# Last batch: first row tile's mean and variance computed on the scalar engine, with new tile order on the vector engine and one more warm-up matmul

A Trainium2 kernel in raw Bass, reviewed for correctness before it was run.

## The reference

~~~python
import numpy as np
import jax
import jax.numpy as jnp
def _softmax(x, axis=-1):
    return jax.nn.softmax(x, axis=axis)
def _gelu(x):
    return jax.nn.gelu(x, approximate=True)
def _silu(x):
    return jax.nn.silu(x)
def _sigmoid(x):
    return jax.nn.sigmoid(x)
def _layernorm(x, axis=-1, eps=1e-05):
    m = jnp.mean(x, axis=axis, keepdims=True)
    v = jnp.var(x, axis=axis, keepdims=True)
    return (x - m) / jnp.sqrt(v + eps)
def _scatter_add(tgt, idx, src, axis=0):
    return tgt.at[idx].add(src)
def _segment_sum(src, seg, n):
    return jax.ops.segment_sum(src, seg, n)
kernel_name = 'mk_cond_seq_d1_seqx_r2_a484a7'
def setup_inputs(seed: int=0):
    np.random.seed(seed)
    _w = jnp.asarray
    def _rec_inputs():
        import jax
        import jax.numpy as jnp
        _rk = jax.random.key(seed)
        x = -7.109e-05 + 0.9999 * jax.random.normal(jax.random.fold_in(_rk, 1), (16, 512, 512), jnp.float32)
        _lenS = 512 - jax.random.randint(jax.random.fold_in(_rk, 7), (16,), 0, max(1, 512 // 4) + 1, jnp.int32)
        _lenS2 = 512 - jax.random.randint(jax.random.fold_in(_rk, 8), (16,), 0, max(1, 512 // 4) + 1, jnp.int32)
        itok_B_0_2 = jax.random.randint(jax.random.fold_in(_rk, 11), (16,), 0, 3, jnp.int32)
        return (x, itok_B_0_2)
    x, itok_B_0_2 = _rec_inputs()
    def _L0_cond_setup():
        import jax, jax.numpy as jnp
        import numpy as np
        H = 512
        EPS = 1e-05
        def _gelu(x):
            return jax.nn.gelu(x, approximate=False)
        key = jax.random.key(seed)
        ks = jax.random.split(key, 16)
        s = 1.0 / np.sqrt(H)
        inp = {'x': jax.random.normal(ks[0], (64, 512, H), dtype=jnp.float32), 'condition': jax.random.randint(ks[1], (64,), 0, 3), 'w1_nr': jax.random.normal(ks[2], (H, H), dtype=jnp.float32) * s, 'b1_nr': jnp.zeros((H,), dtype=jnp.float32), 'w2_nr': jax.random.normal(ks[3], (H, H), dtype=jnp.float32) * s, 'b2_nr': jnp.zeros((H,), dtype=jnp.float32), 'w1_tsr': jax.random.normal(ks[4], (H, H), dtype=jnp.float32) * s, 'b1_tsr': jnp.zeros((H,), dtype=jnp.float32), 'w2_tsr': jax.random.normal(ks[5], (H, H), dtype=jnp.float32) * s, 'b2_tsr': jnp.zeros((H,), dtype=jnp.float32), 'w1_sr': jax.random.normal(ks[6], (H, 2 * H), dtype=jnp.float32) * s, 'b1_sr': jnp.zeros((2 * H,), dtype=jnp.float32), 'w2_sr': jax.random.normal(ks[7], (2 * H, H), dtype=jnp.float32) * (1.0 / np.sqrt(2 * H)), 'b2_sr': jnp.zeros((H,), dtype=jnp.float32), 'w3_sr': jax.random.normal(ks[8], (H, H), dtype=jnp.float32) * s, 'b3_sr': jnp.zeros((H,), dtype=jnp.float32), 'gamma': jnp.ones((H,), dtype=jnp.float32), 'beta': jnp.zeros((H,), dtype=jnp.float32)}
        return inp
    _L0_cond_all = _L0_cond_setup()
    _L0_cond_in = {k: v for k, v in _L0_cond_all.items() if k in ('w1_nr', 'b1_nr', 'w2_nr', 'b2_nr', 'w1_tsr', 'b1_tsr', 'w2_tsr', 'b2_tsr', 'w1_sr', 'b1_sr', 'w2_sr', 'b2_sr', 'w3_sr', 'b3_sr', 'gamma', 'beta')}
    del _L0_cond_all
    return {'x': x, 'itok_B_0_2': itok_B_0_2, 'L0_cond_w1_nr': _L0_cond_in['w1_nr'], 'L0_cond_b1_nr': _L0_cond_in['b1_nr'], 'L0_cond_w2_nr': _L0_cond_in['w2_nr'], 'L0_cond_b2_nr': _L0_cond_in['b2_nr'], 'L0_cond_w1_tsr': _L0_cond_in['w1_tsr'], 'L0_cond_b1_tsr': _L0_cond_in['b1_tsr'], 'L0_cond_w2_tsr': _L0_cond_in['w2_tsr'], 'L0_cond_b2_tsr': _L0_cond_in['b2_tsr'], 'L0_cond_w1_sr': _L0_cond_in['w1_sr'], 'L0_cond_b1_sr': _L0_cond_in['b1_sr'], 'L0_cond_w2_sr': _L0_cond_in['w2_sr'], 'L0_cond_b2_sr': _L0_cond_in['b2_sr'], 'L0_cond_w3_sr': _L0_cond_in['w3_sr'], 'L0_cond_b3_sr': _L0_cond_in['b3_sr'], 'L0_cond_gamma': _L0_cond_in['gamma'], 'L0_cond_beta': _L0_cond_in['beta']}
def reference(x, itok_B_0_2, L0_cond_w1_nr, L0_cond_b1_nr, L0_cond_w2_nr, L0_cond_b2_nr, L0_cond_w1_tsr, L0_cond_b1_tsr, L0_cond_w2_tsr, L0_cond_b2_tsr, L0_cond_w1_sr, L0_cond_b1_sr, L0_cond_w2_sr, L0_cond_b2_sr, L0_cond_w3_sr, L0_cond_b3_sr, L0_cond_gamma, L0_cond_beta):
    import jax
    import jax.numpy as jnp
    def _L0_cond_ref(x, condition, w1_nr, b1_nr, w2_nr, b2_nr, w1_tsr, b1_tsr, w2_tsr, b2_tsr, w1_sr, b1_sr, w2_sr, b2_sr, w3_sr, b3_sr, gamma, beta):
        import jax, jax.numpy as jnp
        import numpy as np
        H = 512
        EPS = 1e-05
        def _gelu(x):
            return jax.nn.gelu(x, approximate=False)
        out_nr = _gelu(jnp.einsum('bth,hk->btk', x, w1_nr) + b1_nr)
        out_nr = jnp.einsum('bth,hk->btk', out_nr, w2_nr) + b2_nr
        out_tsr = _gelu(jnp.einsum('bth,hk->btk', x, w1_tsr) + b1_tsr)
        out_tsr = jnp.einsum('bth,hk->btk', out_tsr, w2_tsr) + b2_tsr
        h = _gelu(jnp.einsum('bth,hk->btk', x, w1_sr) + b1_sr)
        h = _gelu(jnp.einsum('bth,hk->btk', h, w2_sr) + b2_sr)
        out_sr = jnp.einsum('bth,hk->btk', h, w3_sr) + b3_sr
        c = condition[:, None, None]
        out = jnp.where(c == 0, out_nr, jnp.where(c == 1, out_tsr, jnp.where(c == 2, out_sr, jnp.zeros_like(x))))
        y = x + out
        mu = jnp.mean(y, axis=-1, keepdims=True)
        var = jnp.mean((y - mu) ** 2, axis=-1, keepdims=True)
        return (y - mu) * jax.lax.rsqrt(var + EPS) * gamma + beta
    x = _L0_cond_ref(x, itok_B_0_2, L0_cond_w1_nr, L0_cond_b1_nr, L0_cond_w2_nr, L0_cond_b2_nr, L0_cond_w1_tsr, L0_cond_b1_tsr, L0_cond_w2_tsr, L0_cond_b2_tsr, L0_cond_w1_sr, L0_cond_b1_sr, L0_cond_w2_sr, L0_cond_b2_sr, L0_cond_w3_sr, L0_cond_b3_sr, L0_cond_gamma, L0_cond_beta)
    return x
_drawn_inputs = setup_inputs
def setup_inputs(seed=0):
    import zlib
    import numpy as np
    out = dict(_drawn_inputs(seed))
    spreads = {'L0_cond_b1_nr': (0.0, 0.1),
     'L0_cond_b2_nr': (0.0, 0.1),
     'L0_cond_b1_tsr': (0.0, 0.332),
     'L0_cond_b2_tsr': (0.0, 0.1),
     'L0_cond_b1_sr': (0.0, 0.319),
     'L0_cond_b2_sr': (0.0, 0.1),
     'L0_cond_b3_sr': (0.0, 0.1),
     'L0_cond_gamma': (1.0, 0.2),
     'L0_cond_beta': (0.0, 0.1)}
    factors = {}
    for name, (base, spread) in spreads.items():
        noise = np.random.default_rng([zlib.crc32(name.encode()), seed]).standard_normal(out[name].shape)
        drawn = base * np.exp(spread * noise) if base else spread * noise
        out[name] = jnp.asarray(drawn.astype(out[name].dtype))
    for name, factor in factors.items():
        out[name] = (out[name] * factor).astype(out[name].dtype)
    return out
~~~

## The kernel before

This version passed the check below.

~~~python
from contextlib import ExitStack
import concourse.bass as bass
from concourse import mybir
P = 128
NBATCH = 16
T = 512
H = 512
HC = H // P
TT = T // P
EPS = 1e-5
NR, TSR, SR, NONE = 0, 1, 2, 3
W1, W2, W3 = {NR: 0, SR: 8, TSR: 28}, {NR: 4, SR: 16, TSR: 32}, {SR: 24}
N_WCHUNK = 36
PAIRS = {"nr": (0, 4), "sr1": (4, 4), "sr2": (8, 4), "sr3": (12, 2), "tsr": (14, 4)}
B1, B2 = {NR: 0, TSR: 4, SR: 8}, {SR: 16}
N_BCOL = 20
R_GAMMA, R_BETA, N_ROW = 3, 4, 5
POOL_FIRST = [("sr1", 0), ("sr1", 1)]
POOL_SR = [("sr2", 0), ("sr1", 2), ("sr1", 3), ("sr2", 1), ("sr2", 2), ("sr2", 3), ("sr3", 0), ("sr3", 1)]
POOL_TSR = [("tsr", n) for n in range(4)]
POOL_ALL = POOL_SR + POOL_TSR
ORDER = ([(0, 0), (0, 1), (1, 0), (1, 1), (2, 0), (3, 0), (2, 1), (3, 1)] +
         [(j, t) for t in (2, 3) for j in range(4)])
ORDER_SR = [(j, t) for j in range(2) for t in range(TT)] + [(j, t) for t in range(TT) for j in (2, 3)]
FINISHED_BY_OTHERS_END = TT - 1
N_WARM, N_WARM_SHORT = 9, 3
def conditional_mlp(nc, x, x_t, cond, weights, bias_cols, rows, out):
    fp32, fp32r, i32 = mybir.dt.float32, mybir.dt.float32r, mybir.dt.int32
    ALU, ACT = mybir.AluOpType, mybir.ActivationFunctionType
    ctx = ExitStack()
    with ctx:
        def sb(name, shape, dt=fp32):
            return ctx.enter_context(nc.sbuf_tensor(name, shape, dt))
        def sem(name):
            return ctx.enter_context(nc.semaphore(name))
        w_place = (nc.sbuf_base + 31) // 32 * 32
        sb("w_slab", [P, N_WCHUNK, H])
        w_raw = nc.alloc_sbuf_tensor_at("w_raw", [P, N_WCHUNK, H], fp32, offset=w_place)
        w_lo = nc.alloc_sbuf_tensor_at("w_lo", [P, N_WCHUNK, H], fp32r, offset=w_place)
        w_hi = sb("w_hi", [P, N_WCHUNK, H], fp32r)
        stage = sb("stage", [P, 2, 2, T])
        x_hi = sb("x_hi", [P, HC, T], fp32r)
        x_lo = sb("x_lo", [P, HC, T], fp32r)
        g_hi = sb("g_hi", [P, 4, T], fp32r)
        g_lo = sb("g_lo", [P, 4, T], fp32r)
        y = sb("y", [P, TT, H])
        row = sb("row", [P, N_ROW, H])
        bcol = sb("bcol", [P, N_BCOL])
        cond_sb = sb("cond_sb", [1, NBATCH + 1], i32)
        bn = sb("bn", [P, TT, 6])
        mv = sb("mv", [P, TT, 2])
        var_eps = sb("var_eps", [P, TT])
        rstd = sb("rstd", [P, TT])
        power = sb("power", [P, TT])
        unused = sb("unused", [1, 1])
        bank = [ctx.enter_context(nc.psum_tensor(f"bank{i}", [P, 512], fp32)) for i in range(8)]
        g_hi32 = g_hi[:, :, :].bitcast(fp32)
        ones = nc.const_aps.tensor(1.0, [P, 512], mybir.dt.bfloat16)
        x_hi32 = x_hi[:, :, :].bitcast(fp32)
        w_hi32 = w_hi[:, :, :].bitcast(fp32)
        s_cond, s_pad = sem("s_cond"), sem("s_pad")
        s_const = sem("s_const")
        s_rows = sem("s_rows")
        s_power = sem("s_power")
        s_x_piece = [sem(f"s_x_piece{c}") for c in range(2)]
        s_w_piece = [sem(f"s_w_piece{c}") for c in range(2)]
        s_loaded = {(g, n): sem(f"s_loaded_{g}_{n}") for g, (_, count) in PAIRS.items()
                    for n in range(1 if g == "nr" else 0, count)}
        s_full = [sem(f"s_full{f}") for f in range(2)]
        s_stage = [sem(f"s_stage{f}") for f in range(2)]
        s_hi = sem("s_hi")
        s_first, s_first_w, s_nr = sem("s_first"), sem("s_first_w"), sem("s_nr")
        s_split = {g: sem(f"s_split_{g}") for g in ("sr1", "sr2", "sr3", "tsr")}
        s_x01, s_x23 = sem("s_x01"), sem("s_x23")
        s_h, s_g, s_gs = sem("s_h"), sem("s_g"), sem("s_gs")
        s_y, s_acc = sem("s_y"), sem("s_acc")
        s_row = [sem(f"s_x_row{t}") for t in range(TT)]
        s_xb, s_ev, s_bn, s_mv = sem("s_xb"), sem("s_ev"), sem("s_bn"), sem("s_mv")
        s_moments, s_eps, s_var = sem("s_moments"), sem("s_eps"), sem("s_var")
        s_own = sem("s_own")
        s_rstd, s_rstd_end = sem("s_rstd"), sem("s_rstd_end")
        s_v, s_v_end = sem("s_v"), sem("s_v_end")
        s_n = sem("s_n")
        s_fin, s_fin_end = sem("s_fin"), [sem(f"s_fin_end{h}") for h in range(2)]
        s_out = [sem(f"s_out{t}") for t in range(TT)]
        def take(eng, s, n=1):
            eng.wait_ge(s, n)
            eng.sem_inc(s, -n)
        def dispatch(eng, c, body):
            with eng.If_cmp(c, NR, "IS_EQ"):
                body(NR)
            with eng.Else():
                with eng.If_cmp(c, SR, "IS_EQ"):
                    body(SR)
                with eng.Else():
                    with eng.If_cmp(c, TSR, "IS_EQ"):
                        body(TSR)
                    with eng.Else():
                        body(NONE)
        def first_condition(eng):
            eng.wait_ge(s_cond, 16)
            eng.wait_ge(s_pad, 1)
            c = eng.alloc_register(f"condition_{eng.engine.name}")
            eng.reg_load(c, cond_sb[0:1, 0:1])
            return c
        def batch(eng, c, b, step):
            def read_next():
                nxt = cond_sb[0:1, b + 1:b + 2] if isinstance(b, int) else cond_sb[0:1, bass.ds(b + 1, 1)]
                eng.reg_load(c, nxt)
            dispatch(eng, c, lambda kind: step(kind, read_next))
        def n_hidden(kind):
            return {NR: 4, TSR: 4, SR: 8, NONE: 0}[kind]
        def hidden_bank(kind, j):
            if kind != SR:
                return j
            return (3, 2)[j] if j < 2 else 4 + (j - 2) % 4
        def pair(item):
            group, n = item
            first = 2 * (PAIRS[group][0] + n)
            return slice(first, first + 2)
        halves = [slice(0, H // 2), slice(H // 2, H)]
        out_end = [out.rearrange("b (p c) h -> b p c h", c=TT)[NBATCH - 1, :, TT - 1, h] for h in halves]
        y_end = [y[:, TT - 1, h] for h in halves]
        block = ctx.enter_context(nc.Block())
        @block.sync
        def _(eng):
            x_rows = x.rearrange("b (p c) h -> b p c h", c=TT)
            out_rows = out.rearrange("b (p c) h -> b p c h", c=TT)
            x_halves = x_t.rearrange("b f p n -> (b f) p n")
            def load_pair(item):
                group, n = item
                eng.dma_start(w_raw[:, pair(item), :], weights[PAIRS[group][0] + n].rearrange("p (c n) -> p c n", c=2)
                              ).then_inc(s_loaded[item], 16)
            def tile_of(dram, b, t):
                return dram[bass.ds(b, 1), :, t, :].rearrange("a p h -> p (a h)")
            def store(b, t):
                take(eng, s_fin)
                eng.dma_start(tile_of(out_rows, b, t), y[:, t, :]).then_inc(s_out[t], 16)
            def load_row(b, t):
                eng.dma_start(y[:, t, :], tile_of(x_rows, b, t)).then_inc(s_row[t], 16)
            def load_x(half, f):
                eng.dma_start(stage[:, f, :, :], half.rearrange("p (c n) -> p c n", c=2)).then_inc(s_full[f], 16)
            for c in range(2):
                n = slice(c * T, c * T + T)
                eng.dma_start(stage[:, 0, c, :], x_halves[0][:, n]).then_inc(s_x_piece[c], 16)
                eng.dma_start(w_raw[:, c, :], weights[0][:, n]).then_inc(s_w_piece[c], 16)
            load_x(x_halves[1], 1)
            load_pair(("nr", 1))
            eng.dma_start(bcol[:, :], bias_cols).then_inc(s_const, 16)
            for item in [("nr", 2), ("nr", 3)] + POOL_FIRST:
                load_pair(item)
            eng.dma_start(row[:, :, :].rearrange("p r h -> p (r h)"), rows.rearrange("r h -> (r h)").partition_broadcast(P)
                          ).then_inc(s_rows, 16)
            for f in range(2):
                take(eng, s_stage[f])
                load_x(x_halves[2 + f], f)
            for t in range(TT):
                load_row(0, t)
            landed = POOL_FIRST + POOL_ALL
            for item in POOL_ALL:
                eng.wait_ge(s_loaded[landed[landed.index(item) - 2]], 16)
                load_pair(item)
            def step(b, last=False):
                if not last:
                    for f in range(2):
                        take(eng, s_stage[f])
                        load_x(x_halves[bass.ds(b * 2 + (2 + f), 1), :, :].rearrange("a p n -> p (a n)"), f)
                def reload(t):
                    take(eng, s_out[t], 16)
                    load_row(b, t)
                for t in range(TT):
                    store(b - 1, t)
                    if t >= 2:
                        reload(t - 2)
                reload(2)
                reload(3)
            with eng.Fori(1, NBATCH - 1) as b:
                step(b)
            step(NBATCH - 1, True)
            for t in range(TT - 1):
                store(NBATCH - 1, t)
            take(eng, s_fin_end[0])
            eng.dma_start(out_end[0], y_end[0]).then_inc(s_out[TT - 1], 16)
            for t in range(TT):
                take(eng, s_out[t], 32 if t == TT - 1 else 16)
        @block.tensor
        def _(eng):
            def product(dst, a_hi, a_lo, b_hi, b_lo, first, final):
                eng.matmul(dst, a_hi, b_hi, start=first, stop=False)
                eng.matmul(dst, a_hi, b_lo, start=False, stop=False)
                return eng.matmul(dst, a_lo, b_hi, start=False, stop=final)
            def layer1(kind, j):
                dst, n = bank[hidden_bank(kind, j)][:, :], bass.ts(j % HC, P)
                for c in range(HC):
                    w = W1[kind] + HC * (j // HC) + c
                    if kind == SR and j == 0 and c % 2 == 0:
                        eng.wait_ge(s_split["sr1"], 1 + c // 2)
                    sums = product(dst, w_hi[:, w, n], w_lo[:, w, n], x_hi[:, c, :], x_lo[:, c, :], c == 0, c == HC - 1)
                sums.then_inc(s_h, 1)
            def layer2_sr(j, i):
                w, n = W2[SR] + j, bass.ts(i, P)
                return product(bank[i][:, :], w_hi[:, w, n], w_lo[:, w, n], g_hi[:, j % 4, :], g_lo[:, j % 4, :], j == 0, j == 7)
            def last_layer(w, order, claim):
                seen = 0
                for j, t in order:
                    if j == seen:
                        take(eng, s_gs)
                        seen += 1
                    if claim and j == 0:
                        take(eng, s_acc)
                    n = bass.ts(t, P)
                    sums = product(bank[4 + t][:, :], g_hi[:, j, n], g_lo[:, j, n], w_hi[:, w + j, :], w_lo[:, w + j, :],
                                   j == 0, j == HC - 1)
                    if j == HC - 1:
                        sums.then_inc(s_y, 1)
            def x_taken(f):
                eng.sem_inc(s_stage[f], 1)
            def part(j, c, which):
                dst, n, w = bank[j][:, :], bass.ts(j, P), W1[NR] + c
                a, b = (w_lo if which == 2 else w_hi), (x_lo if which == 1 else x_hi)
                return eng.matmul(dst, a[:, w, n], b[:, c, :], start=c == 0 and which == 0, stop=c == HC - 1 and which == 2)
            def step(kind, read_next):
                if kind == NR:
                    take(eng, s_x01, 1)
                    for c in range(2):
                        eng.wait_ge(s_first, c + 1)
                        eng.wait_ge(s_first_w, c + 1)
                        for which in range(3):
                            if which == 1:
                                if c == 0:
                                    eng.wait_ge(s_nr, 1)
                                else:
                                    take(eng, s_x01, 1)
                                    x_taken(0)
                            if which == 2:
                                eng.wait_ge(s_nr, 2 + c)
                            for j in range(HC):
                                part(j, c, which)
                        if c == 0:
                            read_next()
                    take(eng, s_x23, 1)
                    for c in (2, 3):
                        if c == 3:
                            take(eng, s_x23, 1)
                            x_taken(1)
                        eng.wait_ge(s_first, 3 + c)
                        if c == 2:
                            eng.wait_ge(s_nr, 4)
                        for j in range(2):
                            part(j, c, 0)
                            part(j, c, 1)
                        eng.wait_ge(s_nr, 3 + c)
                        for j in range(2):
                            sums = part(j, c, 2)
                            if c == 3:
                                sums.then_inc(s_h, 1)
                    for j in (2, 3):
                        for c in (2, 3):
                            for which in range(3):
                                sums = part(j, c, which)
                        sums.then_inc(s_h, 1)
                    eng.wait_ge(s_nr, 8)
                    last_layer(W2[kind], ORDER, claim=True)
                    return
                take(eng, s_x01, 2)
                x_taken(0)
                take(eng, s_x23, 2)
                x_taken(1)
                if kind == NONE:
                    read_next()
                    return
                if kind == TSR:
                    eng.wait_ge(s_split["tsr"], 4)
                    for j in range(HC):
                        layer1(kind, j)
                        if j == 0:
                            read_next()
                    last_layer(W2[kind], ORDER, claim=True)
                    return
                for j in range(4):
                    if j >= 2:
                        take(eng, s_acc)
                    layer1(kind, j)
                    if j == 0:
                        read_next()
                for first in (0, 2, 4):
                    eng.wait_ge(s_split["sr2"], first // 2 + 1)
                    for j in (first, first + 1):
                        if j != 1:
                            take(eng, s_gs)
                        for i in range(HC):
                            if j == 0 and i == 2:
                                take(eng, s_gs)
                            layer2_sr(j, i)
                    if first < 4:
                        for j in (first + 4, first + 5):
                            if j < 6:
                                take(eng, s_acc)
                            eng.wait_ge(s_split["sr1"], 4)
                            layer1(kind, j)
                eng.wait_ge(s_split["sr2"], 4)
                take(eng, s_gs, 2)
                for i in range(HC):
                    layer2_sr(6, i)
                    layer2_sr(7, i).then_inc(s_h, 1)
                eng.wait_ge(s_split["sr3"], 2)
                last_layer(W3[SR], ORDER_SR, claim=False)
            for _ in range(N_WARM):
                eng.matmul(bank[7][:, :], ones[:, 0:P], ones, start=True, stop=True)
            for _ in range(N_WARM_SHORT):
                eng.matmul(bank[7][:, 0:P], ones[:, 0:P], ones[:, 0:P], start=True, stop=True)
            eng.sem_inc(s_acc, 4)
            eng.sem_inc(s_x01, 1)
            eng.sem_inc(s_x23, 1)
            cond_of = first_condition(eng)
            def kinds(b):
                def read_next():
                    eng.reg_load(cond_of, cond_sb[0:1, bass.ds(b + 1, 1)])
                def body(kind):
                    with nc.body(f"tensor_kind_{kind}", valid_engines=[eng.engine]):
                        ahead = eng.mark_branch_hint_location()
                        step(kind, read_next)
                        eng.br("tensor_kinds_end").branch_hint(ahead)
                def test(kind, otherwise):
                    eng.br_cmp(cond_of, kind, on_true=f"tensor_kind_{kind}", on_false=otherwise, comp_op="IS_EQ")
                test(NR, "tensor_not_nr")
                body(NR)
                with nc.body("tensor_not_nr", valid_engines=[eng.engine]):
                    test(SR, "tensor_not_sr")
                body(SR)
                with nc.body("tensor_not_sr", valid_engines=[eng.engine]):
                    test(TSR, f"tensor_kind_{NONE}")
                body(TSR)
                body(NONE)
                nc.switch_bb("tensor_kinds_end")
            with eng.Fori(0, NBATCH) as b:
                kinds(b)
        @block.scalar
        def _(eng):
            def gelu(psum, slot, col, landed=1):
                if landed:
                    take(eng, s_h, landed)
                b = bcol[:, col:col + 1]
                eng.activation(g_hi[:, slot, :], psum, ACT.Gelu, bias=b)
                eng.activation(psum, psum, ACT.Gelu, bias=b).then_inc(s_g, 1)
            def split_x(f):
                take(eng, s_full[f], 16)
                eng.copy(x_hi[:, 2 * f:2 * f + 2, :], stage[:, f, :, :]).then_inc(s_hi, 1)
            def body(kind, read_next, last):
                for j in range(n_hidden(kind)):
                    gelu(bank[hidden_bank(kind, j)][:, :], j % 4, B1[kind] + j)
                read_next()
                if kind == SR:
                    for i in range(HC):
                        gelu(bank[i][:, :], i, B2[SR] + i, (1, 1, 2, 0)[i])
                if not last:
                    split_x(0)
                    split_x(1)
                for t in range(FINISHED_BY_OTHERS_END if last else TT):
                    take(eng, s_v)
                    if kind != NONE:
                        eng.sem_inc(s_acc, 1)
                    take(eng, s_rstd)
                    eng.activation(y[:, t, :], y[:, t, :], ACT.Copy, scale=rstd[:, t:t + 1]).then_inc(s_n, 1)
            eng.dma_start(cond_sb[:, 0:NBATCH], cond.rearrange("(a b) -> a b", a=1)).then_inc(s_cond, 16)
            eng.wait_ge(s_power, 1)
            eng.activation(unused[0:1, :], power[0:1, 0:1], ACT.Gelu)
            def hi(dst, src, landed):
                eng.wait_ge(landed, 16)
                eng.copy(dst, src).then_inc(s_first, 1)
            for c in range(2):
                hi(x_hi[:, c, :], stage[:, 0, c, :], s_x_piece[c])
            for c in (2, 3):
                hi(x_hi[:, c, :], stage[:, 1, c - 2, :], s_full[1])
            eng.sem_inc(s_full[1], -16)
            for c in (2, 3):
                hi(w_hi[:, c, :], w_raw[:, c, :], s_loaded["nr", 1])
            for n in (2, 3):
                hi(w_hi[:, pair(("nr", n)), :], w_raw[:, pair(("nr", n)), :], s_loaded["nr", n])
            eng.wait_ge(s_const, 16)
            cond_of = first_condition(eng)
            with eng.Fori(0, NBATCH - 1) as b:
                batch(eng, cond_of, b, lambda kind, read_next: body(kind, read_next, False))
            batch(eng, cond_of, NBATCH - 1, lambda kind, read_next: body(kind, read_next, True))
            take(eng, s_fin_end[1])
            eng.dma_start(out_end[1], y_end[1]).then_inc(s_out[TT - 1], 16)
        @block.vector
        def _(eng):
            def lo_chunk(psum, slot):
                take(eng, s_g)
                eng.tensor_tensor(g_lo[:, slot, :], psum, g_hi32[:, slot, :], ALU.subtract).then_inc(s_gs, 1)
            def split_x(f, done, n):
                c = slice(2 * f, 2 * f + 2)
                take(eng, s_hi)
                eng.tensor_tensor(x_lo[:, c, :], stage[:, f, :, :], x_hi32[:, c, :], ALU.subtract).then_inc(done, n)
            def made_in(kind, t):
                return y[:, t, :] if kind == NONE else bank[4 + t][:, :]
            def residual(kind, t):
                take(eng, s_xb)
                if kind != NONE:
                    take(eng, s_y)
                    eng.tensor_tensor(bank[4 + t][:, :], bank[4 + t][:, :], y[:, t, :], ALU.add).then_inc(s_ev, 1)
            def stats(kind, t):
                if kind != NONE:
                    take(eng, s_ev)
                eng.bn_stats(bn[:, t, :], made_in(kind, t)).then_inc(s_bn, 1)
            def moments(kind, t):
                take(eng, s_bn)
                eng.bn_aggr(mv[:, t, :], bn[:, t, :]).then_inc(s_mv, 1)
            def centre(kind, t, done=s_v):
                eng.scalar_tensor_tensor(out=y[:, t, :], in0=made_in(kind, t), scalar=mv[:, t, 0:1], in1=row[:, R_GAMMA, :],
                                         op0=ALU.subtract, op1=ALU.mult).then_inc(done, 1)
            def variance(t, n=1):
                take(eng, s_mv, n)
                eng.tensor_scalar(var_eps[:, t:t + n], mv[:, t:t + n, 1], EPS, None, ALU.add).then_inc(s_var, n)
            def finish(t):
                take(eng, s_v_end)
                take(eng, s_rstd_end)
                for h in range(2):
                    eng.scalar_tensor_tensor(out=y_end[h], in0=y_end[h], scalar=rstd[:, t:t + 1], in1=row[:, R_BETA, halves[h]],
                                             op0=ALU.mult, op1=ALU.add).then_inc(s_fin_end[h], 1)
            def hidden(kind):
                for j in range(n_hidden(kind)):
                    lo_chunk(bank[hidden_bank(kind, j)][:, :], j % 4)
                if kind == SR:
                    for i in range(HC):
                        lo_chunk(bank[i][:, :], i)
            def body(kind, read_next):
                read_next()
                hidden(kind)
                split_x(0, s_x01, 2)
                split_x(1, s_x23, 2)
                eng.wait_ge(s_rows, 16)
                for t in range(0, TT, 2):
                    residual(kind, t)
                    residual(kind, t + 1)
                    stats(kind, t)
                    stats(kind, t + 1)
                    moments(kind, t)
                    moments(kind, t + 1)
                    if t == 0:
                        take(eng, s_mv, 2)
                        eng.sem_inc(s_moments, 2)
                    else:
                        variance(t, 2)
                    centre(kind, t)
                    centre(kind, t + 1)
            def body_end(kind, read_next):
                hidden(kind)
                residual(kind, 0)
                stats(kind, 0)
                residual(kind, 1)
                moments(kind, 0)
                stats(kind, 1)
                variance(0)
                centre(kind, 0)
                moments(kind, 1)
                residual(kind, 2)
                variance(1)
                centre(kind, 1)
                stats(kind, 2)
                moments(kind, 2)
                variance(2)
                centre(kind, 2)
                residual(kind, 3)
                stats(kind, 3)
                moments(kind, 3)
                variance(3)
                centre(kind, 3, s_v_end)
                finish(TT - 1)
            eng.memset(cond_sb[0:1, NBATCH:NBATCH + 1], 0).then_inc(s_pad, 1)
            def lo(dst, raw, hi32, n_first, done):
                if n_first:
                    eng.wait_ge(s_first, n_first)
                eng.tensor_tensor(dst, raw, hi32, ALU.subtract).then_inc(done, 1)
            def x_low(c, n_first, done):
                lo(x_lo[:, c, :], stage[:, c // 2, c % 2, :], x_hi32[:, c, :], n_first, done)
            def w_low(c, n_first):
                lo(w_lo[:, c, :], w_raw[:, c, :], w_hi32[:, c, :], n_first, s_nr)
            for c in range(2):
                eng.wait_ge(s_w_piece[c], 16)
                eng.tensor_copy(w_hi[:, c, :], w_raw[:, c, :]).then_inc(s_first_w, 1)
                x_low(c, c + 1, (s_nr, s_x01)[c])
                eng.wait_ge(s_first_w, c + 1)
                w_low(c, 0)
            x_low(2, 3, s_nr)
            x_low(3, 4, s_x23)
            w_low(2, 5)
            w_low(3, 6)
            for n in (2, 3):
                w_low(pair(("nr", n)), 5 + n)
            cond_of = first_condition(eng)
            with eng.Fori(0, NBATCH - 1) as b:
                batch(eng, cond_of, b, body)
            batch(eng, cond_of, NBATCH - 1, body_end)
        @block.gpsimd
        def _(eng):
            def split_hi(item):
                c = pair(item)
                eng.wait_ge(s_loaded[item], 16)
                eng.tensor_scalar(w_hi[:, c, :], w_raw[:, c, :], 1.0, 0.0, ALU.mult, ALU.add).then_inc(s_own, 1)
            def split_lo(item):
                c = pair(item)
                take(eng, s_own)
                eng.tensor_tensor(w_lo[:, c, :], w_raw[:, c, :], w_hi32[:, c, :], ALU.subtract).then_inc(s_split[item[0]], 1)
            def split(item):
                split_hi(item)
                split_lo(item)
            def split_lo_chunk(item, c):
                if c == 0:
                    take(eng, s_own)
                n = pair(item).start + c
                lo = eng.tensor_tensor(w_lo[:, n, :], w_raw[:, n, :], w_hi32[:, n, :], ALU.subtract)
                if c == 1:
                    lo.then_inc(s_split[item[0]], 1)
            def add_bias(kind, tiles=range(TT)):
                for t in tiles:
                    take(eng, s_row[t], 16)
                    if kind == NONE:
                        eng.sem_inc(s_xb, 1)
                    else:
                        eng.tensor_tensor(y[:, t, :], y[:, t, :], row[:, kind, :], ALU.add).then_inc(s_xb, 1)
            def deviations(t, n):
                if t == 0:
                    take(eng, s_moments, n)
                    eng.tensor_scalar(var_eps[:, t:t + n], mv[:, t:t + n, 1], EPS, None, ALU.add).then_inc(s_eps, n)
                    take(eng, s_eps, n)
                else:
                    take(eng, s_var, n)
                eng.tensor_tensor(rstd[:, t:t + n], var_eps[:, t:t + n], power[:, t:t + n], ALU.pow).then_inc(s_rstd, n)
            def deviation_end(t, done=s_rstd):
                take(eng, s_var)
                eng.tensor_tensor(rstd[:, t:t + 1], var_eps[:, t:t + 1], power[:, t:t + 1], ALU.pow).then_inc(done, 1)
            def shift(t):
                take(eng, s_n)
                eng.tensor_tensor(y[:, t, :], y[:, t, :], row[:, R_BETA, :], ALU.add).then_inc(s_fin, 1)
            def deviations_of_all():
                for t in (0, 2):
                    deviations(t, 2)
            def shift_all():
                for t in range(TT):
                    shift(t)
            def bias(kind, read_next):
                read_next()
                add_bias(kind)
            def bias_end(kind, read_next):
                add_bias(kind)
            eng.memset(power[:, :], -0.5).then_inc(s_power, 1)
            eng.wait_ge(s_power, 1)
            split(POOL_FIRST[0])
            split_hi(POOL_FIRST[1])
            split_lo_chunk(POOL_FIRST[1], 0)
            eng.wait_ge(s_rows, 16)
            cond_of = first_condition(eng)
            cond_of_0 = eng.alloc_register("first_condition_Pool")
            eng.reg_load(cond_of_0, cond_sb[0:1, 0:1])
            def first(kind, read_next):
                read_next()
                if kind == SR:
                    split_lo_chunk(POOL_FIRST[1], 1)
                    add_bias(kind)
                else:
                    add_bias(kind, (0, 1))
                    split_lo_chunk(POOL_FIRST[1], 1)
                    add_bias(kind, (2, 3))
                if kind == NR:
                    deviations(0, 2)
                    split_hi(POOL_SR[0])
                    deviations(2, 2)
                    split_lo(POOL_SR[0])
                    for item in POOL_SR[1:6]:
                        split(item)
                    shift_all()
                    for item in POOL_SR[6:]:
                        split(item)
                elif kind == SR:
                    for item in POOL_SR:
                        split(item)
                    deviations_of_all()
                    shift_all()
                elif kind == TSR:
                    for item in POOL_TSR:
                        split(item)
                    deviations_of_all()
                    shift_all()
                    for item in POOL_SR:
                        split(item)
                else:
                    deviations_of_all()
                    shift_all()
                    for item in POOL_SR:
                        split(item)
            batch(eng, cond_of, 0, first)
            def split_tsr(items):
                with eng.If_cmp(cond_of_0, TSR, "IS_NE"):
                    for item in items:
                        split(item)
            def second(kind, read_next):
                bias(kind, read_next)
                ahead = len(POOL_TSR) if kind == TSR else 3
                split_tsr(POOL_TSR[:ahead])
                deviations_of_all()
                shift_all()
                if ahead < len(POOL_TSR):
                    split_tsr(POOL_TSR[ahead:])
            batch(eng, cond_of, 1, second)
            batch(eng, cond_of, 2, bias)
            with eng.Fori(3, NBATCH - 1) as b:
                deviations_of_all()
                shift_all()
                batch(eng, cond_of, b, bias)
            deviations_of_all()
            shift_all()
            batch(eng, cond_of, NBATCH - 1, bias_end)
            deviation_end(0)
            deviation_end(1)
            shift(0)
            deviation_end(2)
            shift(1)
            shift(2)
            deviation_end(3, s_rstd_end)
def kernel(x, itok_B_0_2, L0_cond_w1_nr, L0_cond_b1_nr, L0_cond_w2_nr, L0_cond_b2_nr, L0_cond_w1_tsr, L0_cond_b1_tsr,
           L0_cond_w2_tsr, L0_cond_b2_tsr, L0_cond_w1_sr, L0_cond_b1_sr, L0_cond_w2_sr, L0_cond_b2_sr, L0_cond_w3_sr,
           L0_cond_b3_sr, L0_cond_gamma, L0_cond_beta):
    import numpy as np
    import concourse.bacc as bacc
    from concourse.bass_utils import run_bass_kernel_spmd
    x = np.ascontiguousarray(x)
    def by_column(w):
        h, n = w.shape
        return np.asarray(w).reshape(P, HC, n // H, H).transpose(1, 2, 0, 3).reshape(-1, P, H)
    def by_half(w):
        h, n = w.shape
        return np.asarray(w).reshape(P, HC, n // H, H).transpose(2, 1, 0, 3).reshape(-1, P, H)
    def by_chunk(w):
        return np.asarray(w).reshape(-1, P, H)
    chunks = np.concatenate([
        by_column(L0_cond_w1_nr), by_chunk(L0_cond_w2_nr), by_half(L0_cond_w1_sr), by_chunk(L0_cond_w2_sr),
        by_chunk(L0_cond_w3_sr), by_column(L0_cond_w1_tsr), by_chunk(L0_cond_w2_tsr)])
    arrays = {
        "x": x,
        "x_t": np.ascontiguousarray(
            x.reshape(NBATCH, P, TT, P, HC).transpose(0, 4, 3, 2, 1).reshape(NBATCH, 2, 2, P, T).transpose(0, 1, 3, 2, 4)
        ).reshape(NBATCH, 2, P, 2 * T),
        "cond": np.ascontiguousarray(itok_B_0_2),
        "weights": np.ascontiguousarray(chunks.reshape(N_WCHUNK // 2, 2, P, H).transpose(0, 2, 1, 3)).reshape(-1, P, 2 * H),
        "bias_cols": np.ascontiguousarray(np.concatenate([
            np.asarray(L0_cond_b1_nr), np.asarray(L0_cond_b1_tsr), np.asarray(L0_cond_b1_sr), np.asarray(L0_cond_b2_sr)]).reshape(N_BCOL, P).T),
        "rows": np.stack([np.asarray(a) for a in (L0_cond_b2_nr, L0_cond_b2_tsr, L0_cond_b3_sr, L0_cond_gamma, L0_cond_beta)]),
    }
    nc = bacc.Bacc("TRN2", target_bir_lowering=False, num_devices=1)
    args = [nc.dram_tensor(n, a.shape, mybir.dt.from_np(a.dtype), kind="ExternalInput").ap() for n, a in arrays.items()]
    out = nc.dram_tensor("out", x.shape, mybir.dt.float32, kind="ExternalOutput").ap()
    conditional_mlp(nc, *args, out)
    result = run_bass_kernel_spmd(nc, [arrays], core_ids=[0])
    return result.results[0]["out"]
~~~

## The change

In the last batch no later work hides the LayerNorm tail, so the change shortens the vector engine's chain there. The scalar engine, which no longer has an x split to do, computes tile 0's statistics with accumulating activations: a Copy for the sum, then a Square biased by minus the mean for the squared deviations. Meanwhile the vector engine adds the residual of tile 1 and takes its bn_stats. The vector engine is released to centre tile 0 while the scalar engine is still forming variance plus epsilon for the Pool engine. One more short warm-up matmul is added.

~~~diff
--- before.py
+++ after.py
@@ -22,9 +22,9 @@
 ORDER = ([(0, 0), (0, 1), (1, 0), (1, 1), (2, 0), (3, 0), (2, 1), (3, 1)] +
          [(j, t) for t in (2, 3) for j in range(4)])
 ORDER_SR = [(j, t) for j in range(2) for t in range(TT)] + [(j, t) for t in range(TT) for j in (2, 3)]
 FINISHED_BY_OTHERS_END = TT - 1
-N_WARM, N_WARM_SHORT = 9, 3
+N_WARM, N_WARM_SHORT = 9, 4
 def conditional_mlp(nc, x, x_t, cond, weights, bias_cols, rows, out):
     fp32, fp32r, i32 = mybir.dt.float32, mybir.dt.float32r, mybir.dt.int32
     ALU, ACT = mybir.AluOpType, mybir.ActivationFunctionType
     ctx = ExitStack()
@@ -52,8 +52,9 @@
         var_eps = sb("var_eps", [P, TT])
         rstd = sb("rstd", [P, TT])
         power = sb("power", [P, TT])
         unused = sb("unused", [1, 1])
+        total, minus_mean, squares, eps = sb("total", [P, 1]), sb("minus_mean", [P, 1]), sb("squares", [P, 1]), sb("eps", [P, 1])
         bank = [ctx.enter_context(nc.psum_tensor(f"bank{i}", [P, 512], fp32)) for i in range(8)]
         g_hi32 = g_hi[:, :, :].bitcast(fp32)
         ones = nc.const_aps.tensor(1.0, [P, 512], mybir.dt.bfloat16)
         x_hi32 = x_hi[:, :, :].bitcast(fp32)
@@ -78,8 +79,9 @@
         s_xb, s_ev, s_bn, s_mv = sem("s_xb"), sem("s_ev"), sem("s_bn"), sem("s_mv")
         s_moments, s_eps, s_var = sem("s_moments"), sem("s_eps"), sem("s_var")
         s_own = sem("s_own")
         s_rstd, s_rstd_end = sem("s_rstd"), sem("s_rstd_end")
+        s_made, s_total, s_mean, s_squares, s_stats0 = sem("s_made"), sem("s_total"), sem("s_mean"), sem("s_squares"), sem("s_stats0")
         s_v, s_v_end = sem("s_v"), sem("s_v_end")
         s_n = sem("s_n")
         s_fin, s_fin_end = sem("s_fin"), [sem(f"s_fin_end{h}") for h in range(2)]
         s_out = [sem(f"s_out{t}") for t in range(TT)]
@@ -345,16 +347,30 @@
                 eng.activation(psum, psum, ACT.Gelu, bias=b).then_inc(s_g, 1)
             def split_x(f):
                 take(eng, s_full[f], 16)
                 eng.copy(x_hi[:, 2 * f:2 * f + 2, :], stage[:, f, :, :]).then_inc(s_hi, 1)
+            def first_tile_statistics(kind):
+                made = y[:, 0, :] if kind == NONE else bank[4][:, :]
+                take(eng, s_made)
+                eng.activation(bank[0][:, :], made, ACT.Copy, accum_out=total[:, :]).then_inc(s_total, 1)
+                take(eng, s_total)
+                eng.activation(minus_mean[:, :], total[:, :], ACT.Copy, scale=-1.0 / H).then_inc(s_mean, 1)
+                eng.activation(mv[:, 0, 0:1], total[:, :], ACT.Copy, scale=1.0 / H)
+                take(eng, s_mean)
+                eng.activation(bank[0][:, :], made, ACT.Square, bias=minus_mean[:, :], accum_out=squares[:, :]).then_inc(s_squares, 1)
+                take(eng, s_squares)
+                eng.sem_inc(s_stats0, 1)
+                eng.activation(var_eps[:, 0:1], squares[:, :], ACT.Identity, scale=1.0 / H, bias=eps[:, :]).then_inc(s_var, 1)
             def body(kind, read_next, last):
                 for j in range(n_hidden(kind)):
                     gelu(bank[hidden_bank(kind, j)][:, :], j % 4, B1[kind] + j)
                 read_next()
                 if kind == SR:
                     for i in range(HC):
                         gelu(bank[i][:, :], i, B2[SR] + i, (1, 1, 2, 0)[i])
-                if not last:
+                if last:
+                    first_tile_statistics(kind)
+                else:
                     split_x(0)
                     split_x(1)
                 for t in range(FINISHED_BY_OTHERS_END if last else TT):
                     take(eng, s_v)
@@ -394,13 +410,15 @@
                 take(eng, s_hi)
                 eng.tensor_tensor(x_lo[:, c, :], stage[:, f, :, :], x_hi32[:, c, :], ALU.subtract).then_inc(done, n)
             def made_in(kind, t):
                 return y[:, t, :] if kind == NONE else bank[4 + t][:, :]
-            def residual(kind, t):
+            def residual(kind, t, done=s_ev):
                 take(eng, s_xb)
                 if kind != NONE:
                     take(eng, s_y)
-                    eng.tensor_tensor(bank[4 + t][:, :], bank[4 + t][:, :], y[:, t, :], ALU.add).then_inc(s_ev, 1)
+                    eng.tensor_tensor(bank[4 + t][:, :], bank[4 + t][:, :], y[:, t, :], ALU.add).then_inc(done, 1)
+                elif done is s_made:
+                    eng.sem_inc(s_made, 1)
             def stats(kind, t):
                 if kind != NONE:
                     take(eng, s_ev)
                 eng.bn_stats(bn[:, t, :], made_in(kind, t)).then_inc(s_bn, 1)
@@ -446,19 +464,17 @@
                     centre(kind, t)
                     centre(kind, t + 1)
             def body_end(kind, read_next):
                 hidden(kind)
-                residual(kind, 0)
-                stats(kind, 0)
+                residual(kind, 0, s_made)
                 residual(kind, 1)
-                moments(kind, 0)
                 stats(kind, 1)
-                variance(0)
+                moments(kind, 1)
+                take(eng, s_stats0)
                 centre(kind, 0)
-                moments(kind, 1)
-                residual(kind, 2)
                 variance(1)
                 centre(kind, 1)
+                residual(kind, 2)
                 stats(kind, 2)
                 moments(kind, 2)
                 variance(2)
                 centre(kind, 2)
@@ -544,8 +560,9 @@
                 read_next()
                 add_bias(kind)
             def bias_end(kind, read_next):
                 add_bias(kind)
+            eng.memset(eps[:, :], EPS)
             eng.memset(power[:, :], -0.5).then_inc(s_power, 1)
             eng.wait_ge(s_power, 1)
             split(POOL_FIRST[0])
             split_hi(POOL_FIRST[1])
~~~

## The check

The check is the build for the chip, then a run in the instruction-level simulator with its race detector on. The run must end, and the outputs must be finite and agree with the reference within bounds. The ways it can end:

A. it passes
B. a data race: two accesses to the same memory (SBUF, PSUM or DRAM) that nothing orders, a PSUM bank conflict among them
C. a semaphore race: a wait that different increments can meet, or an increment or clear that is not ordered with a wait and can change what the wait sees
D. deadlock or hang: instructions wait on each other for ever, whether the build finds the cycle, the simulator stops, or the run times out
E. NaN or inf turns up in an output or on the way
F. wrong values: finite, but they differ from the reference by more than the check allows
G. a read of memory that was never written or still holds another tile's data, or an access out of bounds
H. the build refuses the kernel: no space, an operand or instruction that the hardware rules do not allow, or a check of the builder such as low-precision accumulation
I. the chip stops the program with an error

## The review, before the run

**Least trusted: `s_var` in the last batch.** Before the change, every increment of `s_var` came from the vector engine in program order, so Pool's n-th `take(eng, s_var)` meant tile n. Now tile 0's increment comes from the scalar engine: `eng.activation(var_eps[:, 0:1], ...).then_inc(s_var, 1)`. Tile 1's still comes from the vector engine, in `variance(1)`.

The scalar engine runs `take(eng, s_squares)`, then `eng.sem_inc(s_stats0, 1)`, and only then issues the `var_eps` activation. The vector engine runs `take(eng, s_stats0)`, `centre(kind, 0)`, then `variance(1)`. `variance(1)` waits only on `s_mv`, which the vector engine itself raised. Nothing after `s_stats0` orders it behind the scalar activation.

Pool's `deviation_end(0)` waits for `s_var` ≥ 1 and reads `var_eps[:, 0:1]`. Either increment can meet that wait. If the vector engine's lands first, Pool raises an old `var_eps` to the power -0.5 for tile 0.

In time the right one should win. A [P,1] activation with a pointer bias takes about 0.3 µs, while `centre` streams 512 elements at 0.96 GHz, over 0.5 µs, before `variance(1)` starts. The values are therefore probably right in the run, but only by timing, and a race detector looks for order.

The older two-producer cases differ. For `s_x01`, the tensor engine's own `sem_inc` precedes its take in program order. For `s_out[3]`, the final wait asks for 32, the sum of both DMAs.

**Other places, checked**

- `bank[0]` as scratch: the last gelu and `lo_chunk` on it precede `residual(kind, 0, s_made)` in vector order, and the tensor engine has no later write there. Safe.
- `bank[4]`: the tensor engine finished it (`s_y`) and the vector engine added the residual (`s_made`). The scalar engine reads it twice. The vector engine reads it again only after `s_stats0`, raised after `s_squares`. No collision; `residual(1)` is on `bank[5]`.
- `total`, `minus_mean`, `squares`: each read after a write on the same engine has a take in between (`s_total`, `s_mean`, `s_squares`). Safe.
- `mv[:, 0, 0:1]`: its write carries no increment, but the later Square completes after it and its `s_squares` is taken before `s_stats0`. The vector engine's accesses from batch 14 are covered by `s_v`.
- `eps`: Pool's memset precedes the `power` memset, whose `s_power` the scalar engine waits on. `split_lo_chunk` already relies on a later Pool instruction's increment in the same way.
- Old `var_eps[:, 0:1]` accesses by Pool in batch 14 come before the `s_rstd` that the scalar engine takes.
- Counts in `body_end`: `s_ev`, `s_bn` and `s_mv` each have three increments and three takes. `s_var` has 1 + 3 increments against four takes. `s_made` and `s_stats0` have one each. The totals balance; only the owner of the first `s_var` increment is open.
- Deadlock: the scalar engine waits on `s_made`, which needs Pool's `s_xb` and the tensor engine's `s_y`. Those need `s_acc` from batch 14 and gelus already issued. No cycle.
- NONE branch: `s_made` is raised after `s_xb` is taken, so the row has landed.
- Space: about 202.5 KiB per partition was in use; four [P,1] tensors add little. The Trainium skill's SBUF page gives about 208 KiB usable. Semaphores number about 74; the core has 256, of which some are reserved.
- Numerics: sum/H, then the mean of (x − mean)² plus EPS, in fp32. This matches the reference.
- Build: Square and Identity take pointer biases as Gelu does; Copy uses an immediate scale. `accum_out` is new in this file, a small risk.
- The extra warm-up matmul writes `bank[7]` with `start=True`, before any real use.

Chances: A 13%, B 9%, C 71%, D 1%, E 1%, F 2%, G 1%, H 2%, I 0%.

Forecast: C.

## The result

The version failed with a semaphore race.

~~~text
SemaphoreRace: DVE (I-1900) increments semaphore 155:s_var from 0 to 1 and is not ordered after Pool (I-2854)'s wait for it >= 1, which can be met by Activation (I-1276) (incremented it to 1) and also by this update: on hardware the wait may pass after either.
~~~

## The repair

A later version passed the same check. Against the failing version:

~~~diff
--- before.py
+++ after.py
@@ -80,7 +80,8 @@
         s_moments, s_eps, s_var = sem("s_moments"), sem("s_eps"), sem("s_var")
         s_own = sem("s_own")
         s_rstd, s_rstd_end = sem("s_rstd"), sem("s_rstd_end")
-        s_made, s_total, s_mean, s_squares, s_stats0 = sem("s_made"), sem("s_total"), sem("s_mean"), sem("s_squares"), sem("s_stats0")
+        s_made, s_total, s_mean, s_squares, s_stats0, s_var0 = [
+            sem(n) for n in ("s_made", "s_total", "s_mean", "s_squares", "s_stats0", "s_var0")]
         s_v, s_v_end = sem("s_v"), sem("s_v_end")
         s_n = sem("s_n")
         s_fin, s_fin_end = sem("s_fin"), [sem(f"s_fin_end{h}") for h in range(2)]
@@ -359,7 +360,7 @@
                 eng.activation(bank[0][:, :], made, ACT.Square, bias=minus_mean[:, :], accum_out=squares[:, :]).then_inc(s_squares, 1)
                 take(eng, s_squares)
                 eng.sem_inc(s_stats0, 1)
-                eng.activation(var_eps[:, 0:1], squares[:, :], ACT.Identity, scale=1.0 / H, bias=eps[:, :]).then_inc(s_var, 1)
+                eng.activation(var_eps[:, 0:1], squares[:, :], ACT.Identity, scale=1.0 / H, bias=eps[:, :]).then_inc(s_var0, 1)
             def body(kind, read_next, last):
                 for j in range(n_hidden(kind)):
                     gelu(bank[hidden_bank(kind, j)][:, :], j % 4, B1[kind] + j)
@@ -544,8 +545,8 @@
                 else:
                     take(eng, s_var, n)
                 eng.tensor_tensor(rstd[:, t:t + n], var_eps[:, t:t + n], power[:, t:t + n], ALU.pow).then_inc(s_rstd, n)
-            def deviation_end(t, done=s_rstd):
-                take(eng, s_var)
+            def deviation_end(t, done=s_rstd, ready=s_var):
+                take(eng, ready)
                 eng.tensor_tensor(rstd[:, t:t + 1], var_eps[:, t:t + 1], power[:, t:t + 1], ALU.pow).then_inc(done, 1)
             def shift(t):
                 take(eng, s_n)
@@ -629,7 +630,7 @@
             deviations_of_all()
             shift_all()
             batch(eng, cond_of, NBATCH - 1, bias_end)
-            deviation_end(0)
+            deviation_end(0, ready=s_var0)
             deviation_end(1)
             shift(0)
             deviation_end(2)
~~~

## Which parts matter

Each of these was run through the same check:

- only the part of the repair at lines 83 to 83 (from `s_made, s_total, s_mean, s_squares, s_stats0 = sem("s_made"), sem("s_t`) of the failing version: failed with a semaphore race, as before
- only the part of the repair at lines 547 to 548 (from `def deviation_end(t, done=s_rstd):`) of the failing version: failed with a semaphore race, as before
- the repair without its part at lines 362 to 362 (from `eng.activation(var_eps[:, 0:1], squares[:, :], ACT.Identity, scale=1.0`) of the failing version: deadlocked ("DeadlockException: Deadlock detected! / simulate(): machine quiescent with 5 timeline(s) still parked — deadlock: /   core 0 I-1281: parked on SemWait { wait: SyncWait { sync_type: semaphore, id: 157, ant_name: Some("s_rstd"), wait_mode: sem_ge_imm, wait_value: Some(1), wait_reg: None }, receive_overhead_ns: 4 }")
- the repair without its part at lines 632 to 632 (from `deviation_end(0)`) of the failing version: failed with a data race ("RaceCondition: Single-core race (core 0) / READ(var_eps) without proper synchronization with prior op WRITE(var_eps) which is Activation instruction #329, but this READ is only synchronized with Activation instructions through #328. / Prior Instruction I-1276 : ACT Activation out=[dt.float32@var_eps_set:[[4, 128], [1, 1]]] in=[dt.float32@squares_set:[[1, 128], [1, 1]], dt.float32@eps_set:[[1, 128], [1, 1]], 0.001953125, 0] func=ActivationFunctionType.Identity  update:S[s_var0]++1")

## Why

**The fault.** In the last batch, `s_var` has two producers on different engines, and nothing orders one behind the other. Tile 0's increment now comes from the scalar engine: `eng.activation(var_eps[:, 0:1], squares[:, :], ACT.Identity, scale=1.0 / H, bias=eps[:, :]).then_inc(s_var, 1)`. The increments for tiles 1 to 3 still come from the vector engine's `variance(t)`.

Pool consumes them one at a time through `take(eng, s_var)` in `deviation_end`. That wait is `>= 1`, so it cannot tell who raised the count.

**Order of events.** The scalar engine takes `s_squares`, runs `eng.sem_inc(s_stats0, 1)`, and only then issues the `var_eps` activation. The vector engine needs only `s_stats0` to run `centre(kind, 0)` and then `variance(1)`. The one wait inside `variance(1)`, on `s_mv`, is met by the vector engine's own `moments(kind, 1)`. The vector increment is therefore ordered neither after the scalar increment nor after Pool's wait.

In the simulated order the activation came first: the tool says I-1276 incremented the semaphore to 1. The vector increment I-1900 then goes "from 0 to 1", which fits Pool having already subtracted its 1. By code order I-1900 is `variance(1)` and I-2854 is the wait in `deviation_end(0)`. That mapping is read from the code, since the message names no lines.

The totals balance, at 1 + 3 increments against four takes, so counting alone cannot show the fault. Before the change all four increments came from the vector engine in program order, so Pool's n-th take could only mean the n-th tile.

**The repair.** Tile 0 gets its own semaphore, `s_var0`. The activation raises it, and `deviation_end(0, ready=s_var0)` takes it. `s_var` again has the vector engine as its only producer. This cures the fault: Pool now reads `var_eps[:, 0:1]` only after the activation that writes it.

The part runs show what each piece does.

- Declaring `s_var0` alone (line 83), or giving `deviation_end` a `ready` argument that defaults to `s_var` (lines 547 to 548), leaves the semaphore race. They are only plumbing for the other two lines.
- Without line 632, Pool's first take can be met only by the vector engine. The run reports a data race: the read of `var_eps` is synchronised with Activation instructions only "through #328", while the write is #329. This proves that the vector engine's increment carries no order over the scalar engine's write.
- Without line 362, nothing raises `s_var0`. In Pool's code the take in `deviation_end(0, ready=s_var0)` stands before the `pow` that raises `s_rstd`. In the scalar engine's code `take(eng, s_rstd)` stands after `first_tile_statistics(kind)`. The scalar engine, parked on `s_rstd`, waits for Pool, and Pool waits for an increment that no line makes. Pool's position is inferred, because the message prints only the scalar engine's wait.

So lines 362 and 632 must move together, and the other two parts let them be written.

**Not involved.** The repaired version keeps the extra warm-up matmul, the `eps` memset, the scratch use of `bank[0]`, `s_made`, and the order of `body_end`, and it passes.

**Not settled.** No run shows whether the values would have been right had the checker not stopped the version. Raising `s_stats0` only after the activation has completed would also give an order, at the cost of a later `centre`; not run.

## On a chip

It could do harm: if the vector engine's increment landed first, Pool could compute tile 0's `rstd` from the `var_eps` left by an earlier batch, and the last batch's tile 0 would then be wrong with no error. The code's timing makes that order unlikely, since a 512-element `centre` stands before `variance(1)`, but the tool message says the wait may pass after either on hardware, and the Trainium skill's architecture page says engines synchronise only through semaphores.

## The review in hindsight

The review was right in both letter and cause. The deciding step was to list the producers of `s_var` before and after the change, and then to look for an edge between them: "Nothing after `s_stats0` orders it behind the scalar activation." It saw that `sem_inc(s_stats0, 1)` stands before the `var_eps` activation, and that `variance(1)` otherwise waits only on the vector engine's own `s_mv`.

It did not let the balanced totals close the question: "only the owner of the first `s_var` increment is open." It also kept timing apart from order. It expected the activation to win the race, which the message confirms for the simulated run, and still forecast a failure because the detector looks for order. The places it called safe were left unchanged by the repair, which passed.

## What to carry to other kernels

When a change moves one producer of a counted semaphore to another engine, list every increment that can meet each wait; equal totals of increments and takes do not show whose increment was consumed. A `>= 1` wait that stands for a particular piece of data needs a producer that is alone on that semaphore, or whose increments are ordered against the others, unless the waiting engine itself has already made and taken the others, as the tensor engine does with `s_x01`. When a signal is raised early to release a second engine, check whether that engine can then raise a semaphore that the first has yet to raise. Give the moved producer its own semaphore and change the increment and the wait together: here one without the other gave a deadlock or a data race.
